# A change to a kernel

A Trainium2 kernel in raw Bass. Each change is traced through the code before it is run; then its result is given, and at the end why.

## The inputs

From the reference program:

~~~python
kernel_name = 'mk_early_fusion_d2_tok_img4096_r4_d87b9f'
~~~

The reference program's inputs, by name, type and shape:

~~~text
x: float32 [16, 128, 64, 2]
txt: float32 [16, 77, 1024]
L0_tok_log_dt: float32 [128, 2]
L0_tok_Lambda: float32 [64, 2]
L0_attn_weight: float32 [1024, 1024]
L0_attn_mask: int32 [1024, 1024]
L0_ffn_w_gate: float32 [512, 1024]
L0_ffn_s_wgate: float32 [512]
L0_ffn_w_up: float32 [512, 1024]
L0_ffn_s_wup: float32 [512]
L0_ffn_w_down: float32 [1024, 512]
L0_ffn_s_wdown: float32 [1024]
L0_ffn_inv_gate: float32 [1024]
L0_ffn_inv_up: float32 [1024]
L0_ffn_inv_inter: float32 [512]
L1_attn_mask: int32 [1024, 1024]
L1_attn_weight: float32 [1024, 1024]
L1_attn_bias: float32 [1024]
L1_ffn_w_up_codes: int32 [2818048]
L1_ffn_w_up_absmax: float32 [44032]
L1_ffn_b_up: float32 [2752]
L1_ffn_w_up_lora_a: float32 [1024, 16]
L1_ffn_w_up_lora_b: float32 [16, 2752]
L1_ffn_w_down_codes: int32 [2818048]
L1_ffn_w_down_absmax: float32 [44032]
L1_ffn_b_down: float32 [1024]
L1_ffn_w_down_lora_a: float32 [2752, 16]
L1_ffn_w_down_lora_b: float32 [16, 1024]
~~~

## The kernel

This version passes the check below. Parts that the changes do not touch are left out, as marked.

~~~python
import math
from contextlib import ExitStack
import numpy as np
import concourse.bass as bass
import concourse.mybir as mybir
F32 = mybir.dt.float32
F16 = mybir.dt.float16
BF16 = mybir.dt.bfloat16
I32 = mybir.dt.int32
ALU = mybir.AluOpType
ACT = mybir.ActivationFunctionType
AX = mybir.AxisListType
P = 128
B, HCH, NST, TXT, D = 16, 128, 64, 77, 1024
TOK_TILES = B * HCH // P
TXT_ROWS = B * TXT
TXT_TILES = -(-TXT_ROWS // P)
TILES = TOK_TILES + TXT_TILES
ROWS = TILES * P
KC = D // P
HALF = 512
# ... lines 22 to 24 left out
HJ = -(-HID // P)
RANK = 16
NFB = 64
TB = 256
BLOCKS = ROWS // TB
XS = 64.0
WS = 1024.0
# ... lines 32 to 47 left out
def semaphores(nc, ctx, prefix):
# ... lines 49 to 57 left out
def mixer(nc, io, h0, keep):
    NA, NB = D // P, P
    G = 16
# ... lines 61 to 63 left out
    with ExitStack() as ctx:
        sb = lambda n, s, d=F32: ctx.enter_context(nc.sbuf_tensor("mix_" + n, s, d))
        sem = semaphores(nc, ctx, "mix_")
# ... lines 67 to 108 left out
        ps = ctx.enter_context(nc.psum_tensor("mix_ps", [P, G, NB], F32))
        loaded, chain, act_done = sem("loaded"), sem("chain"), sem("act_done")
        angle1, angle2, mag2, e2_mag = sem("angle1"), sem("angle2"), sem("mag2"), sem("e2_mag")
        e2_sin, e2_ready, m1_ready, m1u = sem("e2_sin"), sem("e2_ready"), sem("m1_ready"), sem("m1u")
        k_done, k_taken, k_stored, txt_copied = sem("k_done"), sem("k_taken"), sem("k_stored"), sem("txt_copied")
        uv_ready, gchain = sem("uv_ready"), sem("gchain")
        e2_made = sem("e2_made")
# ... lines 116 to 118 left out
        def _(sp):
# ... lines 120 to 123 left out
            nc.sync.dma_start(ldt[:], io["ldt"].unsqueeze(0).to_broadcast([P, 2, HCH])).then_inc(loaded, 16)
            nc.sync.dma_start(cst[:], io["mixc"][:]).then_inc(loaded, 16)
            nc.sync.dma_start(h0[B * HCH:ROWS, :], io["txt"][:]).then_inc(txt_copied, 16)
            with sp.Fori(0, STEPS) as g:
                sp.wait_ge(k_taken, g + 2)
                for a in range(NA):
                    nc.sync.dma_start(h0v[:, bass.ds(g * G, G), a, :], ev[a * B:(a + 1) * B]).then_inc(k_stored, 16)
# ... lines 131 to 133 left out
        def _(dve):
# ... lines 135 to 178 left out
            for i, dst in enumerate((X, Y)):
                yv, kv = U[:, 0:HCH // 2].rearrange("p h c -> p (h c)"), V[:, 0:HCH // 2].rearrange("p h c -> p (h c)")
                d2 = dst.rearrange("p h a -> p (h a)")
                link(v.tensor_tensor(yv.rearrange("p (h a) -> p h a", a=NA), dtn[:].unsqueeze(2).to_broadcast([P, HCH, NA]),
                                     pa[:].unsqueeze(1).to_broadcast([P, HCH, NA]), ALU.mult))
                link(v.tensor_scalar(kv, yv, cst[:, i:i + 1], MAGIC, ALU.add, ALU.add))
                link(v.tensor_scalar(kv, kv, MAGIC, None, ALU.subtract))
                link(v.scalar_tensor_tensor(out=d2, in0=yv, scalar=cst[:, i:i + 1], in1=kv, op0=ALU.add, op1=ALU.subtract))
            v.tensor_tensor(er[:], dre[:].unsqueeze(2).to_broadcast([P, HCH, NA]),
                            pa[:].unsqueeze(1).to_broadcast([P, HCH, NA]), ALU.mult).then_inc(angle1, 1)
# ... lines 189 to 192 left out
            link(v.scalar_tensor_tensor(out=fl(cr[:]), in0=fl(cr[:]), scalar=-2.0, in1=fl(em[:]), op0=ALU.mult, op1=ALU.add))
            link(v.tensor_tensor(ci[:], ex[:], sn[:, 0:2], ALU.mult))
            link(v.tensor_scalar(tmp[:], ci[:, 1], lam[:, 1:2], None, ALU.mult))
            link(v.scalar_tensor_tensor(out=xr[:], in0=cr[:, 1], scalar=lam[:, 0:1], in1=tmp[:], op0=ALU.mult, op1=ALU.subtract))
            link(v.tensor_scalar(tmp[:], ci[:, 1], lam[:, 0:1], None, ALU.mult))
            link(v.scalar_tensor_tensor(out=xi[:], in0=cr[:, 1], scalar=lam[:, 1:2], in1=tmp[:], op0=ALU.mult, op1=ALU.add))
            link(v.tensor_tensor(tmp[:], xr[:], xr[:], ALU.mult))
            link(v.tensor_tensor(mg[:], xi[:], xi[:], ALU.mult))
            link(v.scalar_tensor_tensor(out=mg[:], in0=mg[:], scalar=1e-7, in1=tmp[:], op0=ALU.add, op1=ALU.add))
# ... lines 202 to 204 left out
            link(v.tensor_tensor(fr[:], fr[:], tmp[:], ALU.add))
# ... lines 206 to 208 left out
            link(v.tensor_tensor(fi[:], fi[:], tmp[:], ALU.subtract))
            link(v.tensor_tensor(fi[:], fi[:], mg[:], ALU.mult))
            bc = lambda t: t[:].unsqueeze(2).to_broadcast([P, HCH, B])
            link(v.tensor_tensor(U[:], w[:, 0], bc(fr), ALU.mult))
            link(v.tensor_tensor(tw[:], w[:, 1], bc(fi), ALU.mult))
            link(v.tensor_tensor(U[:], U[:], tw[:], ALU.subtract))
            link(v.tensor_tensor(V[:], w[:, 0], bc(fi), ALU.mult))
            link(v.tensor_tensor(tw[:], w[:, 1], bc(fr), ALU.mult))
            link(v.tensor_tensor(V[:], V[:], tw[:], ALU.add))
# ... lines 218 to 222 left out
            with dve.Fori(0, STEPS) as g:
                hs = bass.ds(g * G, G)
# ... lines 225 to 230 left out
                step(v.tensor_tensor(y2[:], dtn[:, hs].unsqueeze(2).to_broadcast([P, G, NB]),
                                     pb[:].unsqueeze(1).to_broadcast([P, G, NB]), ALU.mult))
                step(v.tensor_scalar(f2(k2), f2(y2), cst[:, 2:3], MAGIC, ALU.add, ALU.add))
                step(v.tensor_scalar(f2(k2), f2(k2), MAGIC, None, ALU.subtract))
                v.scalar_tensor_tensor(out=f2(y2), in0=f2(y2), scalar=cst[:, 2:3], in1=f2(k2),
                                       op0=ALU.add, op1=ALU.subtract).then_inc(angle2, 1)
                dve.wait_ge(k_done, g + 1)
                step(v.tensor_tensor(m2[:], V[:, hs].unsqueeze(2).to_broadcast([P, G, NA, B]),
                                     Y[:, hs].unsqueeze(3).to_broadcast([P, G, NA, B]), ALU.mult))
                dve.wait_ge(m1u, g + 1)
                v.tensor_tensor(m1[:], m1[:], m2[:], ALU.add).then_inc(m1_ready, 1)
                assert c[0] == K
        @blk.scalar
        def _(act):
            act.wait_ge(angle1, 1)
            nc.scalar.activation(sn[:], nt[:], ACT.Sin, scale=TWO_PI)
            nc.scalar.activation(X[:], X[:], ACT.Sin, scale=TWO_PI)
            nc.scalar.activation(Y[:], Y[:], ACT.Sin, scale=TWO_PI)
# ... lines 249 to 251 left out
            with act.Fori(0, STEPS) as g:
# ... lines 253 to 255 left out
                nc.scalar.activation(y2[:], y2[:], ACT.Sin, scale=TWO_PI).then_inc(e2_sin, 1)
                act.wait_ge(k_done, g + 2)
                act.wait_ge(k_stored, g * (NA * 16) + NA * 16)
                nc.scalar.activation(ev[:], ps[:], ACT.Copy).then_inc(k_taken, 1)
        @blk.gpsimd
        def _(pool):
            pool.wait_ge(uv_ready, 1)
            pool.sem_inc(e2_made, 1)
            with pool.Fori(0, STEPS) as g:
                hs = bass.ds(g * G, G)
                pool.wait_ge(e2_made, g + 1)
                nc.gpsimd.tensor_tensor(e2[:], dre[:, hs].unsqueeze(2).to_broadcast([P, G, NB]),
                                        pb[:].unsqueeze(1).to_broadcast([P, G, NB]), ALU.mult).then_inc(mag2, 1)
                pool.wait_ge(k_done, g + 1)
                nc.gpsimd.tensor_tensor(m1[:], U[:, hs].unsqueeze(2).to_broadcast([P, G, NA, B]),
                                        X[:, hs].unsqueeze(3).to_broadcast([P, G, NA, B]), ALU.mult).then_inc(m1u, 1)
# ... lines 272 to 275 left out
        def _(pe):
            pe.sem_inc(k_done, 1)
            with pe.Fori(0, STEPS) as g:
# ... lines 279 to 281 left out
                for h in range(G):
                    last = nc.tensor.matmul(ps[:, h], m1[:, h].rearrange("p a c -> p (a c)"), s2[:, h],
                                            start=True, stop=True)
                last.then_inc(k_done, 1)
def run_steps(eng, tasks):
    lo = min(-off for off, n, _ in tasks)
    hi = max(n - off for off, n, _ in tasks)
    cuts = sorted({c for off, n, _ in tasks for c in (-off, n - off)} | {lo, hi})
    def step(s, active):
        for off, _, do in active:
            do(s + off, (s + off) % 2, (s + off) // 2)
    for a, b in zip(cuts, cuts[1:]):
        active = [x for x in tasks if -x[0] <= a and b <= x[1] - x[0]]
        if a % 2 and a < b:
            step(a, active)
            a += 1
        if (b - a) // 2 >= 2 and a >= 0:
            with eng.Fori(a // 2, b // 2) as i:
                for c in range(2):
                    for off, _, do in active:
                        k, q = divmod(c + off, 2)
                        do(2 * i + (2 * k + q), q, i + k)
            a = b // 2 * 2
        for s in range(a, b):
            step(s, active)
def masked_weights(nc, ctx, name, w_hi, w_lo, w_in, mask_in, ones_blocks, psum, mask, w, phase_sem):
    BW = 32
    NG = D // BW
    part = ctx.enter_context(nc.sbuf_tensor(f"{name}_part", [P, NG], F32))
    on = ctx.enter_context(nc.sbuf_tensor(f"{name}_on", [P, NG], F32))
    sem = lambda n: phase_sem(f"m_{n}")
    loaded, summed, blocks, on_ready, masked, hi_done, lo_done = (
        sem(n) for n in ("w_loaded", "mask_summed", "block_sums", "on_ready", "w_masked", "w_hi_done", "w_lo_done"))
    chunk = lambda t, k: t[:, bass.ds(k, 1), :].rearrange("p o n -> p (o n)")
    def sp_steps(sp):
        sp.sem_inc(lo_done, 1)
        with sp.Fori(0, KC) as k:
            sp.wait_ge(lo_done, k + 1)
            nc.sync.dma_start(mask[:], mask_in[bass.ds(k, 1)].rearrange("o p n -> (o p) n")).then_inc(loaded, 16)
            nc.sync.dma_start(w[:], w_in[bass.ds(k, 1)].rearrange("o p n -> (o p) n")).then_inc(loaded, 16)
    def dve_steps(dve):
        with dve.Fori(0, KC) as k:
            dve.wait_ge(loaded, 32 * k + 32)
            nc.vector.tensor_reduce(part[:], mask[:].rearrange("p (g i) -> p g i", i=BW), AX.X, ALU.add).then_inc(summed, 1)
            dve.wait_ge(blocks, k + 1)
            nc.vector.tensor_scalar(on[:], psum[:, 0:NG], 0.0, WS, ALU.is_gt, ALU.mult).then_inc(on_ready, 1)
            dve.wait_ge(on_ready, k + 1)
            wv = w[:].rearrange("p (g i) -> p g i", i=BW)
            nc.vector.tensor_tensor(wv, wv, on[:].unsqueeze(2).to_broadcast([P, NG, BW]), ALU.mult).then_inc(masked, 1)
            dve.wait_ge(hi_done, k + 1)
            nc.vector.tensor_tensor(chunk(w_lo, k), w[:], chunk(w_hi, k), ALU.subtract).then_inc(lo_done, 1)
    def act_steps(act):
        with act.Fori(0, KC) as k:
            act.wait_ge(masked, k + 1)
            nc.scalar.activation(chunk(w_hi, k), w[:], ACT.Copy).then_inc(hi_done, 1)
    def pe_steps(pe):
        with pe.Fori(0, KC) as k:
            pe.wait_ge(summed, k + 1)
            nc.tensor.matmul(psum[:, 0:NG], ones_blocks[:], part[:], start=True, stop=True).then_inc(blocks, 1)
    return sp_steps, dve_steps, act_steps, pe_steps, lo_done
def projection(nc, io, keep, layer, h_in, h_out, w_in, mask_in, bias_in, codes_in, absmax_in, la_in, lb_in,
               wq_out, is_up, xt_out):
    ident, ones_blocks = keep
    NU, NR = HJ, 6 if xt_out is not None else 4
    with ExitStack() as ctx:
        nm = f"pj{layer}_"
        sb = lambda n, s, d=F32: ctx.enter_context(nc.sbuf_tensor(nm + n, s, d))
        pb = lambda n, s, d=F32: ctx.enter_context(nc.psum_tensor(nm + n, s, d))
        sem = semaphores(nc, ctx, nm)
        two = lambda n, s, d=F32: [sb(f"{n}{i}", s, d) for i in range(2)]
        w_hi, w_lo = sb("w_hi", [P, KC, D], F16), sb("w_lo", [P, KC, D], F16)
        hring = sb("hring", [P, NR, D])
        xn = sb("xn", [P, D])
        xh, xl = two("xh", [P, D], F16), two("xl", [P, D], F16)
        xth, xtl = two("xth", [P, KC, P], F16), two("xtl", [P, KC, P], F16)
        st, mv = two("st", [P, 12]), two("mv", [P, 5])
        mhalf = sb("mhalf", [P, 1])
        bias = sb("bias", [P, D])
# ... lines 360 to 381 stand in the diff
        (lora_zero, lora_hi, lora_parts, pow_const, stats, aggr, var_ready, rstd_ready, xn_ready, hi_ready, lo_ready,
         transposed, xt_ready, mm_done, out_ready, biased, u_ready, rise_lines, fall_lines, rise_part, rise_ready,
         fall_part, fall_ready, shape_ready, scaled, lora_done, wfull, w_hi_ready, w_lo_ready) = (sem(n) for n in (
# ... lines 385 to 393 stand in the diff
        h = lambda i, q: hring[:, bass.ds((i % (NR // 2)) * 2 + q, 1), :].rearrange("p o d -> p (o d)")
        DESCALE = 1.0 / (XS * WS)
        SL = math.sqrt(WS)
        @blk.sync
        def _(sp):
            nc.sync.dma_start(offs[:], io["nf4_offs"][:]).then_inc(consts, 16)
            sp.wait_ge(lora_zero, 1)
            for g in range(3):
                nc.sync.dma_start(la[32 * g:32 * g + RANK], la_in[:]).then_inc(consts, 16)
                nc.sync.dma_start(lb[32 * g:32 * g + RANK], lb_in[:]).then_inc(consts, 16)
            if bias_in is not None:
                nc.sync.dma_start(bias[:], bias_in.unsqueeze(0).to_broadcast([P, D])).then_inc(consts, 16)
            mw[0](sp)
            sp.wait_ge(mw[4], KC + 1)
            for q in range(2):
                sp.sem_inc(h_stored[q], 16 * (NR // 2))
                sp.sem_inc(h_loaded[q], 16)
            def load_rows(t, q, i):
                sp.wait_ge(h_stored[q], 16 * i + 16)
# ... lines 413 to 424 stand in the diff
                else:
                    sp.wait_ge(xn4_ready, t + 1)
                sp.wait_ge(h_stored[q], 16 * i + 16 * (NR // 2))
                nc.sync.dma_start(h_out[bass.ds(t * P, P), :], h(i, q)).then_inc(h_stored[q], 16)
            def store_weights(t, q, i):
                sp.wait_ge(w_lo_ready, t + 2)
# ... lines 431 to 438 stand in the diff
                sp.wait_ge(w_stored[q], 16 * (1 + NU // 2))
                if xt_out is not None:
                    sp.wait_ge(x_stored[q], 16 * (1 + TILES // 2))
# ... lines 442 to 449 stand in the diff
            dve.wait_ge(lora_parts, 1)
            v.tensor_tensor(lah[32:48], la[32:48], lah[32:48], ALU.subtract)
            v.tensor_tensor(lbh[64:80], lb[64:80], lbh[64:80], ALU.subtract).then_inc(lora_parts, 1)
            mw[1](dve)
# ... lines 454 to 460 stand in the diff
            if xt_out is not None:
                dve.sem_inc(lo4_ready, 1)
            def moments(t, q, src, st, mv, s_stats, s_aggr, s_var):
                v.memset(mv[q][:, 4:5], 0.0)
                for half in range(2):
                    last = v.bn_stats(st[q][:, 6 * half:6 * half + 6], src[:, HALF * half:HALF * (half + 1)])
                last.then_inc(s_stats, 1)
                dve.wait_ge(s_stats, t + 1)
                v.memset(mv[q][:, 4:5], 0.0)
                v.bn_aggr(mv[q][:, 0:2], st[q][:]).then_inc(s_aggr, 1)
                dve.wait_ge(s_aggr, t + 1)
                v.tensor_scalar(mv[q][:, 2:3], mv[q][:, 1:2], EPS, XS ** -2, ALU.add, ALU.mult).then_inc(s_var, 1)
            def row_moments(t, q, i):
                dve.wait_ge(h_loaded[q], 16 * i + 32)
                moments(t, q, h(i, q), st, mv, stats, aggr, var_ready)
            def normalise(t, q, i):
                dve.wait_ge(rstd_ready, t + 1)
                dve.wait_ge(lo_ready, t + 1)
                v.tensor_scalar(xn[:], h(i, q), mv[q][:, 0:1], mv[q][:, 3:4], ALU.subtract, ALU.mult).then_inc(xn_ready, 1)
            def low_part(t, q, i):
                dve.wait_ge(hi_ready, t + 1)
# ... lines 482 to 511 stand in the diff
                for half in range(2):
                    cols = h(i, q)[:, HALF * half:HALF * (half + 1)]
                    last = v.scalar_tensor_tensor(out=cols, in0=pO[q][:, half], scalar=DESCALE, in1=cols,
                                                  op0=ALU.mult, op1=ALU.add)
                last.then_inc(out_ready, 1)
            def moments4(t, q, i):
                dve.wait_ge(out_ready, t + 3)
                moments(t, q, h(i, q), st4, mv4, stats4, aggr4, var4)
            def normalise4(t, q, i):
                dve.wait_ge(rstd4, t + 1)
                dve.wait_ge(lo4_ready, t + 1)
                v.tensor_scalar(xn4[:], h(i, q), mv4[q][:, 0:1], mv4[q][:, 3:4], ALU.subtract, ALU.mult).then_inc(xn4_ready, 1)
            def low_part4(t, q, i):
# ... lines 525 to 547 stand in the diff
                act.sem_inc(w_stored[q], 16)
            def copy_transposed(t, q, i):
                act.wait_ge(transposed, t + 3)
                act.wait_ge(mm_done, t + 1)
                A(xth[q][:], pT[0][:], ACT.Copy)
                A(xtl[q][:], pT[1][:], ACT.Copy).then_inc(xt_ready, 1)
            def high_part(t, q, i):
# ... lines 555 to 572 stand in the diff
                A(wq[q][:, 0], wf[:], ACT.Copy).then_inc(w_hi_ready, 1)
            def high_part4(t, q, i):
                act.wait_ge(xn4_ready, t + 1)
                act.wait_ge(transposed4, t + 1)
                A(xh4[:], xn4[:], ACT.Copy).then_inc(hi4_ready, 1)
# ... lines 578 to 589 stand in the diff
            G.memset(mhalf[:], -0.5).then_inc(pow_const, 1)
            pool.wait_ge(pow_const, 1)
            pool.wait_ge(mw[4], KC + 1)
            def inverse_root(t, q, i):
                pool.wait_ge(var_ready, t + 1)
                G.tensor_tensor(mv[q][:, 3:4], mv[q][:, 2:3], mhalf[:], ALU.pow).then_inc(rstd_ready, 1)
            def inverse_root4(t, q, i):
# ... lines 597 to 615 stand in the diff
            mw[3](pe)
            pe.wait_ge(mw[4], KC + 1)
            pe.wait_ge(lora_parts, 2)
            pe.sem_inc(transposed, 2)
            pe.sem_inc(mm_done, 2)
            if xt_out is not None:
                pe.sem_inc(transposed4, 1)
            def turn(src_hi, src_lo):
                for k in range(KC):
                    nc.tensor.transpose(pT[0][:, k], src_hi[:, k * P:(k + 1) * P], ident[:])
                for k in range(KC):
                    last = nc.tensor.transpose(pT[1][:, k], src_lo[:, k * P:(k + 1) * P], ident[:])
                return last
            def transpose_rows(t, q, i):
                pe.wait_ge(lo_ready, t + 2)
# ... lines 631 to 636 stand in the diff
                pe.wait_ge(xt_ready, min(t + 5, TILES) + 1 if isinstance(t, int) else t + 6)
                turn(xh4, xl4).then_inc(transposed4, 1)
            def product(q, half):
                cols = slice(HALF * half, HALF * (half + 1))
                for k in range(KC):
                    for n, (a, b) in enumerate(((xth, w_hi), (xth, w_lo), (xtl, w_hi))):
                        last = mm(pO[q][:, half], a[q][:, k], b[:, k, cols],
                                  start=(k == 0 and n == 0), stop=(k == KC - 1 and n == 2))
                return last
            def first_half(t, q, i):
                pe.wait_ge(xt_ready, t + 2)
                pe.wait_ge(out_ready, t + 1)
                product(q, 0)
            def lora(t, q, i):
                pe.wait_ge(wfull, t + 1)
                if is_up:
                    for k in range(KC):
                        last = mm(pL[:, k // 4, (k % 4) * P:(k % 4 + 1) * P], lah[:, k * P:(k + 1) * P],
                                  lbh[:, bass.ds(t * P, P)], start=True, stop=True)
                else:
                    for half in range(2):
                        last = mm(pL[:, half], lah[:, bass.ds(t * P, P)], lbh[:, HALF * half:HALF * (half + 1)],
                                  start=True, stop=True)
                last.then_inc(lora_done, 1)
            def second_half(t, q, i):
                product(q, 1).then_inc(mm_done, 1)
            run_steps(pe, [(1, TILES, transpose_rows)] + [(-3, TILES, transpose_rows4)] * (xt_out is not None)
                      + [(0, TILES, first_half), (0, NU, lora), (0, TILES, second_half)])
def swiglu(nc, io, ident, h_in, h_out):
    NR = 8
    with ExitStack() as ctx:
        nm = "ff_"
        sb = lambda n, s, d=F32: ctx.enter_context(nc.sbuf_tensor(nm + n, s, d))
        pb = lambda n, s, d=F32: ctx.enter_context(nc.psum_tensor(nm + n, s, d))
        sem = semaphores(nc, ctx, nm)
        two = lambda n, s, d=F32: [sb(f"{n}{i}", s, d) for i in range(2)]
        hring = sb("hring", [P, NR, D])
        stage = [sb(f"stage{i}", [P, 8 * FI]) for i in range(3)]
        wg, wu, wd = sb("wg", [P, KC, FI], F16), sb("wu", [P, KC, FI], F16), sb("wd", [P, FC, D], F16)
        sg, su, sd = sb("sg", [P, FI]), sb("su", [P, FI]), sb("sd", [P, D])
        ig, iu, ii = sb("ig", [P, D]), sb("iu", [P, D]), sb("ii", [P, FI])
        mhalf = sb("mhalf", [P, 1])
        st, mv = two("st", [P, 12]), two("mv", [P, 5])
        xb = two("xb", [P, D], BF16)
        xsg, xsu = two("xsg", [P, D]), two("xsu", [P, D])
        am = two("am", [P, 2])
        scring = sb("scring", [P, 4, 2])
        sc, iv = two("sc", [P, 2]), two("iv", [P, 2])
        tg, tu = sb("tg", [P, D]), sb("tu", [P, D])
        qg, qu = two("qg", [P, D], F16), two("qu", [P, D], F16)
        qgT, quT = two("qgT", [P, KC, P], F16), two("quT", [P, KC, P], F16)
        gs, us, sl = sb("gs", [P, FI]), sb("us", [P, FI]), sb("sl", [P, FI])
        inter, ib, xi, ti = sb("inter", [P, FI]), sb("ib", [P, FI], BF16), sb("xi", [P, FI]), sb("ti", [P, FI])
        qi, qiT = sb("qi", [P, FI], F16), sb("qiT", [P, FC, P], F16)
        ami, sci, ivi = two("ami", [P, 1]), two("sci", [P, 1]), two("ivi", [P, 1])
        y = sb("y", [P, D])
        pTg, pTu, pTi = pb("pTg", [P, KC, P], F16), pb("pTu", [P, KC, P], F16), pb("pTi", [P, FC, P], F16)
        pG, pU, pD = pb("pG", [P, HALF]), pb("pU", [P, HALF]), pb("pD", [P, 2, HALF])
        h_loaded = [sem(f"h_loaded{i}") for i in range(2)]
        h_stored = [sem(f"h_stored{i}") for i in range(2)]
        w_loaded = [sem(f"w_loaded{i}") for i in range(3)]
        names = ("consts w_ready pow_const stats aggr var_ready rstd_ready xb_ready xsg_ready xsu_ready amax_u amax_g scale "
                 "scale_inv tg_ready tu_ready q_ready turned qT_ready gate_up gate_s up_s silu_ready inter_ready clipped "
                 "xi_ready amax_i scale_i scale_i_inv ti_ready qi_ready turned_i qiT_ready down y_ready out_ready"
                 ).split()
        S = dict(zip(names, (sem(n) for n in names)))
        h = lambda i, q: hring[:, bass.ds((i % (NR // 2)) * 2 + q, 1), :].rearrange("p o d -> p (o d)")
        def scale_of(i, q):
            return scring[:, bass.ds((i % 2) * 2 + q, 1), :].rearrange("p o n -> p (o n)")
        blk = ctx.enter_context(nc.Block())
        N_CONST = 6
        @blk.sync
        def _(sp):
# ... lines 710 to 712 left out
            for dst, src in ((sg, "sg"), (su, "su"), (sd, "sd"), (ig, "ig"), (iu, "iu"), (ii, "ii")):
                nc.sync.dma_start(dst[:], io[src].unsqueeze(0).to_broadcast([P, dst.shape[1]])).then_inc(S["consts"], 16)
# ... lines 715 to 717 left out
            def load_rows(t, q, i):
                sp.wait_ge(h_stored[q], 16 * i + 16)
                sp.wait_ge(h_loaded[q], 16 * i + 16)
                nc.sync.dma_start(h(i, q), h_in[bass.ds(t * P, P), :]).then_inc(h_loaded[q], 16)
            def store_rows(t, q, i):
                sp.wait_ge(S["out_ready"], t + 2)
                sp.wait_ge(h_stored[q], 16 * i + 16 * (NR // 2))
                nc.sync.dma_start(h_out[bass.ds(t * P, P), :], h(i, q)).then_inc(h_stored[q], 16)
            run_steps(sp, [(4, TILES, load_rows), (-3, TILES, store_rows)])
            for q in range(2):
                sp.wait_ge(h_stored[q], 16 * (NR // 2 + TILES // 2))
        @blk.vector
        def _(dve):
# ... lines 731 to 744 left out
            def moments(t, q, i):
                dve.wait_ge(h_loaded[q], 16 * i + 32)
                for half in range(2):
                    last = v.bn_stats(st[q][:, 6 * half:6 * half + 6], h(i, q)[:, HALF * half:HALF * (half + 1)])
                last.then_inc(S["stats"], 1)
# ... lines 750 to 753 left out
                v.tensor_scalar(mv[q][:, 2:3], mv[q][:, 1:2], EPS, None, ALU.add).then_inc(S["var_ready"], 1)
            def normalise(t, q, i):
                dve.wait_ge(S["rstd_ready"], t + 1)
                dve.wait_ge(S["xsu_ready"], t + 1)
                v.tensor_scalar(xb[q][:], h(i, q), mv[q][:, 0:1], mv[q][:, 3:4], ALU.subtract, ALU.mult).then_inc(S["xb_ready"], 1)
# ... lines 759 to 768 left out
            def scales(t, q, i):
# ... lines 770 to 772 left out
                v.tensor_scalar(sc[q][:], am[q][:], 1.0 / QMAX, 1e-8, ALU.mult, ALU.max).then_inc(S["scale"], 1)
                dve.wait_ge(S["scale"], t + 1)
                v.reciprocal(iv[q][:], sc[q][:]).then_inc(S["scale_inv"], 1)
            def quantise(t, q, i):
                dve.wait_ge(S["tg_ready"], t + 3)
                dve.wait_ge(S["turned"], t + 1)
                v.tensor_scalar(qg[q][:], tg[:], MAGIC, QMAX, ALU.subtract, ALU.min)
                dve.wait_ge(S["tu_ready"], t + 3)
                v.tensor_scalar(qu[q][:], tu[:], MAGIC, QMAX, ALU.subtract, ALU.min).then_inc(S["q_ready"], 1)
# ... lines 782 to 805 left out
            def quantise_inter(t, q, i):
                dve.wait_ge(S["ti_ready"], t + 2)
                dve.wait_ge(S["turned_i"], t + 1)
                v.tensor_scalar(qi[:], ti[:], MAGIC, QMAX, ALU.subtract, ALU.min).then_inc(S["qi_ready"], 1)
# ... lines 810 to 823 left out
        def _(act):
            A = nc.scalar.activation
            for n, dst in enumerate((wg, wu, wd)):
                act.wait_ge(w_loaded[n], 16)
                last = A(dst.rearrange("p k n -> p (k n)"), stage[n][:], ACT.Copy)
            last.then_inc(S["w_ready"], 1)
# ... lines 830 to 833 left out
            def to_integers(t, q, i):
                act.wait_ge(S["scale_inv"], t + 1)
                act.wait_ge(S["q_ready"], t + 1)
                A(tg[:], xsg[q][:], ACT.Copy, scale=iv[q][:, 0:1], bias=MAGIC).then_inc(S["tg_ready"], 1)
                A(tu[:], xsu[q][:], ACT.Copy, scale=iv[q][:, 1:2], bias=MAGIC).then_inc(S["tu_ready"], 1)
            def silu(t, q, i):
                act.wait_ge(S["gate_s"], t + 2)
                act.wait_ge(S["inter_ready"], t + 1)
                A(sl[:], gs[:], ACT.Silu).then_inc(S["silu_ready"], 1)
            def to_integers_inter(t, q, i):
                act.wait_ge(S["scale_i_inv"], t + 1)
                act.wait_ge(S["qi_ready"], t + 1)
                A(ti[:], xi[:], ACT.Copy, scale=ivi[q][:], bias=MAGIC).then_inc(S["ti_ready"], 1)
            run_steps(act, [(-2, TILES, to_integers_inter), (2, TILES, to_integers), (-1, TILES, silu)])
        @blk.gpsimd
        def _(pool):
            G = nc.gpsimd
            G.memset(mhalf[:], -0.5).then_inc(S["pow_const"], 1)
# ... lines 852 to 857 left out
            def inverse_root(t, q, i):
                pool.wait_ge(S["var_ready"], t + 1)
                G.tensor_tensor(mv[q][:, 3:4], mv[q][:, 2:3], mhalf[:], ALU.pow).then_inc(S["rstd_ready"], 1)
            def smooth_up(t, q, i):
# ... lines 862 to 864 left out
                G.tensor_tensor(xsu[q][:], xb[q][:], iu[:], ALU.mult).then_inc(S["xsu_ready"], 1)
            def gate_times_up(t, q, i):
# ... lines 867 to 869 left out
                G.tensor_tensor(inter[:], sl[:], us[:], ALU.mult).then_inc(S["inter_ready"], 1)
            def smooth_inter(t, q, i):
                pool.wait_ge(S["clipped"], t + 2)
                pool.wait_ge(S["ti_ready"], t + 1)
                G.tensor_tensor(xi[:], ib[:], ii[:], ALU.mult).then_inc(S["xi_ready"], 1)
            def add_rows(t, q, i):
                pool.wait_ge(S["y_ready"], t + 2)
                G.tensor_tensor(h(i, q), h(i, q), y[:], ALU.add).then_inc(S["out_ready"], 1)
# ... lines 878 to 880 left out
        def _(pe):
# ... lines 882 to 887 left out
            def turn(t, q, i):
                pe.wait_ge(S["q_ready"], t + 2)
                pe.wait_ge(S["qT_ready"], t + 1)
                for src, dst in ((qg, pTg), (qu, pTu)):
                    for k in range(KC):
                        last = nc.tensor.transpose(dst[:, k], src[q][:, k * P:(k + 1) * P], ident[:])
                last.then_inc(S["turned"], 1)
            def turn_inter(t, q, i):
                pe.wait_ge(S["qi_ready"], t + 2)
                pe.wait_ge(S["qiT_ready"], t + 1)
                for k in range(FC):
                    last = nc.tensor.transpose(pTi[:, k], qi[:, k * P:(k + 1) * P], ident[:])
                last.then_inc(S["turned_i"], 1)
            def gate_and_up(t, q, i):
# ... lines 902 to 906 left out
                for k in range(KC):
                    last = mm(pU[:], quT[q][:, k], wu[:, k], start=(k == 0), stop=(k == KC - 1))
                last.then_inc(S["gate_up"], 1)
            def down_product(t, q, i):
                pe.wait_ge(S["qiT_ready"], t + 2)
                pe.wait_ge(S["y_ready"], t + 1)
                for half in range(2):
                    for k in range(FC):
                        last = mm(pD[:, half], qiT[:, k], wd[:, k, HALF * half:HALF * (half + 1)],
                                  start=(k == 0), stop=(k == FC - 1))
                last.then_inc(S["down"], 1)
            run_steps(pe, [(1, TILES, turn), (-2, TILES, turn_inter), (0, TILES, gate_and_up), (-2, TILES, down_product)])
def nf4_forward(nc, io, h_in, out, xt_in, wup_in, wdn_in):
    TT = TB // P
    with ExitStack() as ctx:
        nm = "nf_"
        sb = lambda n, s, d=F32: ctx.enter_context(nc.sbuf_tensor(nm + n, s, d))
        pb = lambda n, s, d=F32: ctx.enter_context(nc.psum_tensor(nm + n, s, d))
        sem = semaphores(nc, ctx, nm)
# ... lines 926 to 935 left out
        consts = sem("consts_loaded")
        up_loaded, dn_loaded = ([sem(f"{n}_loaded{i}") for i in range(2)] for n in ("up", "dn"))
        xt_loaded = [sem(f"xt_loaded{i}") for i in range(2)]
        hr_loaded = [sem(f"hr_loaded{i}") for i in range(2 * TT)]
        hr_stored = [sem(f"hr_stored{i}") for i in range(2 * TT)]
        up_done, relu_ready, hi_ready, lo_ready, down_done, y_done, biased, y_out, bias_ready = (sem(n) for n in (
# ... lines 942 to 945 left out
        def _(sp):
            nc.sync.dma_start(bu[:], io["bu"][:]).then_inc(consts, 16)
            nc.sync.dma_start(bd[:], io["bd"].unsqueeze(0).to_broadcast([P, D])).then_inc(consts, 16)
# ... lines 949 to 955 left out
            def load_rows(first, u):
                nc.sync.dma_start(hr[:, u], rows(h_in, first, u)).then_inc(hr_loaded[u], 16)
            load_x(0, 0)
            for j in range(HJ):
                for dst, src, done in ((wup, wup_in, up_loaded[j % 2]), (wdn, wdn_in, dn_loaded[j % 2])):
                    if j >= 2:
                        sp.wait_ge(done, 16 * (j // 2))
                    flat = "p s k n -> p (s k n)" if dst is wup else "p s n -> p (s n)"
                    nc.sync.dma_start(dst[:, j].rearrange(flat), src[j * P:(j + 1) * P, :]).then_inc(done, 16)
# ... lines 965 to 967 left out
            def next_x(b, q, i):
                first, = first_rows(b + 2, 1)
# ... lines 970 to 985 left out
        def _(act):
            act.sem_inc(relu_ready, 2)
            act.sem_inc(hi_ready, 1)
            with act.Fori(0, BLOCKS * HJ // 2) as n:
                for q in range(2):
# ... lines 991 to 998 left out
                    nc.scalar.activation(x2h[q][:], r[:], ACT.Copy).then_inc(hi_ready, 1)
        @blk.vector
        def _(dve):
# ... lines 1002 to 1005 left out
            def bias_column(j, q):
                v.tensor_scalar(bj[q][:], bu[:, bass.ds(j, 1)], HS, None, ALU.mult).then_inc(bias_ready, 1)
            def low_part(c, q, next_j):
                dve.wait_ge(hi_ready, c + 2)
                v.tensor_tensor(x2l[q][:], r[:], x2h[q][:], ALU.subtract).then_inc(lo_ready, 1)
                bias_column(next_j, q)
            def take_output(b):
                dve.wait_ge(y_done, b + 1)
                for u in range(2 * TT):
                    dve.wait_ge(biased, 2 * TT * b + u + 1)
                    v.scalar_tensor_tensor(out=hr[:, u], in0=pY[u // 2][u % 2][:], scalar=1.0 / (HS * WS),
                                           in1=hr[:, u], op0=ALU.mult, op1=ALU.add).then_inc(y_out, 1)
# ... lines 1018 to 1035 left out
        def _(pool):
            pool.wait_ge(consts, 32)
            with pool.Fori(0, BLOCKS) as b:
                for u in range(2 * TT):
                    pool.wait_ge(hr_loaded[u], 16 * b + 16)
                    nc.gpsimd.tensor_tensor(hr[:, u], hr[:, u], bd[:, HALF * (u % 2):HALF * (u % 2 + 1)],
                                            ALU.add).then_inc(biased, 1)
        @blk.tensor
        def _(pe):
            mm = nc.tensor.matmul
            pe.sem_inc(down_done, 2)
            def up(b, j, i, q, par):
                pe.wait_ge(relu_ready, HJ * b + j + 1)
                pe.wait_ge(up_loaded[q], 16 * i + 16)
                for k in range(KC):
                    for n, (w, x) in enumerate(((0, 0), (1, 0), (0, 1))):
                        last = mm(pU[q][:, 0:TB].rearrange("p (s n) -> p s n", n=P),
                                  wup[:, bass.ds(j, 1), w, k].rearrange("p o n -> p (o n)"), xt[:, par, :, x, k],
                                  start=(k == 0 and n == 0), stop=(k == KC - 1 and n == 2))
                last.then_inc(up_done, 1)
            def down(b, j, i, q, first=False, final=False):
# ... lines 1057 to 1060 left out
                for s in range(TT):
                    for n, (x, w) in enumerate(((x2h, 0), (x2h, 1), (x2l, 0))):
                        for half in range(2):
                            last = mm(pY[s][half][:], x[q][:, s * P:(s + 1) * P],
                                      wdn[:, bass.ds(j, 1), w, HALF * half:HALF * (half + 1)].rearrange("p o n -> p (o n)"),
                                      start=(first and n == 0), stop=(final and n == 2))
                last.then_inc(down_done, 1)
# ... lines 1068 to 1089 left out
def constants(nc, io, ident, ones_blocks, ident32):
    with ExitStack() as ctx:
        loaded = semaphores(nc, ctx, "const_")("loaded")
        blk = ctx.enter_context(nc.Block())
        @blk.sync
        def _(sp):
            nc.sync.dma_start(ident32[:], io["ident"][:]).then_inc(loaded, 16)
            nc.sync.dma_start(ones_blocks[:], io["ones_blocks"][:]).then_inc(loaded, 16)
# ... lines 1098 to 1102 left out
def build(nc, io, out):
# ... lines 1104 to 1107 left out
    with ExitStack() as ctx:
        ident = ctx.enter_context(nc.sbuf_tensor("ident", [P, P], F16))
        ones_blocks = ctx.enter_context(nc.sbuf_tensor("ones_blocks", [P, P], F32))
        with nc.sbuf_tensor("ident32", [P, P], F32) as ident32:
# ... lines 1112 to 1119 left out
def kernel(**a):
# ... lines 1121 to 1123 left out
    A = {k: np.asarray(v) for k, v in a.items()}
# ... lines 1125 to 1171 left out
~~~

## The check

Each version is built for the chip and then run in the instruction-level simulator with its race detector on. The run must end, and the outputs must be finite and agree with the reference within bounds. A version can fail by a data race, a semaphore race, a deadlock, NaN or inf, wrong values, a read of memory that it has not written, or a refusal by the build. The simulator fills memory that was never written with NaN and refuses most reads of bytes that still belong to an earlier tile.

## Change 1, to the kernel above

~~~diff
--- before.py
+++ after.py
@@ -360,22 +360,24 @@
         pT = [pb(f"pT{i}", [P, KC, P], F16) for i in range(2)]
         pO = [pb(f"pO{i}", [P, 2, HALF]) for i in range(2)]
         pL = pb("pL", [P, 2, HALF])
-        codes, amax, u = two("codes", [P, D], I32), two("amax", [P, D]), two("u", [P, D])
-        ln = [sb(f"ln{i}", [P, D]) for i in range(8)]
+        codes, amax, u = sb("codes", [P, D], I32), two("amax", [P, D]), two("u", [P, D], F16)
+        lines_buf = sb("lines", [P, 2, 8, D])
+        ln = [[lines_buf[:, q, k] for k in range(8)] for q in range(2)]
         offs = sb("offs", [P, 8])
         wf = sb("wf", [P, D])
         wq = two("wq", [P, 2, D], F16)
         lw, rw = (D, HJ * P) if is_up else (HJ * P, D)
         LK = 64 + RANK
-        la, lah = sb("la", [LK, lw]), sb("lah", [LK, lw], F16)
-        lb, lbh = sb("lb", [LK, rw]), sb("lbh", [LK, rw], F16)
+        lah, lbh = sb("lah", [LK, lw], F16), sb("lbh", [LK, rw], F16)
+        la, lb = (lines_buf[0:LK, q].rearrange("p k n -> p (k n)")[:, 0:n] for q, n in ((0, lw), (1, rw)))
         if xt_out is not None:
             xn4, xh4, xl4 = sb("xn4", [P, D]), sb("xh4", [P, D], F16), sb("xl4", [P, D], F16)
             xt4 = two("xt4", [P, 2, KC, P], F16)
             st4, mv4 = two("st4", [P, 12]), two("mv4", [P, 5])
         h_loaded = [sem(f"h_loaded{i}") for i in range(2)]
         h_stored = [sem(f"h_stored{i}") for i in range(2)]
-        c_loaded = [sem(f"codes_loaded{i}") for i in range(2)]
+        c_loaded = sem("codes_loaded")
+        a_loaded = [sem(f"absmax_loaded{i}") for i in range(2)]
         w_stored = [sem(f"nf4_stored{i}") for i in range(2)]
         x_stored = [sem(f"x4_stored{i}") for i in range(2)]
         consts = sem("consts_loaded")
@@ -385,9 +387,9 @@
             "lora_zero lora_hi lora_parts pow_const stats aggr var_ready rstd_ready xn_ready hi_ready lo_ready "
             "transposed xt_ready mm_done out_ready biased u_ready rise_lines fall_lines rise_part rise_ready "
             "fall_part fall_ready shape_ready scaled lora_done wfull w_hi_ready w_lo_ready").split())
-        (stats4, aggr4, var4, rstd4, xn4_ready, hi4_ready, lo4_ready, transposed4, xt4_ready) = (sem(n) for n in (
-            "stats4 aggr4 var4 rstd4 xn4_ready hi4_ready lo4_ready transposed4 xt4_ready").split())
-        mw = masked_weights(nc, ctx, nm + "m", w_hi, w_lo, w_in, mask_in, ones_blocks, pL[:, 0], codes[0], amax[0], sem)
+        (stats4, aggr4, var4, rstd4, xn4_ready, hi4_ready, lo4_ready, transposed4, xt4_ready, xt4_low_ready) = (sem(n) for n in (
+            "stats4 aggr4 var4 rstd4 xn4_ready hi4_ready lo4_ready transposed4 xt4_ready xt4_low_ready").split())
+        mw = masked_weights(nc, ctx, nm + "m", w_hi, w_lo, w_in, mask_in, ones_blocks, pL[:, 0], codes, amax[0], sem)
         blk = ctx.enter_context(nc.Block())
         rise, fall = nf4_lines()
         n_const = 1 + 6 + (bias_in is not None)
@@ -413,12 +415,13 @@
                 sp.wait_ge(h_loaded[q], 16 * i + 16)
                 nc.sync.dma_start(h(i, q), h_in[bass.ds(t * P, P), :]).then_inc(h_loaded[q], 16)
             def load_codes(t, q, i):
-                sp.wait_ge(u_ready, t + 1)
+                sp.wait_ge(u_ready, t + 2)
+                nc.sync.dma_start(codes[:], codes_in[bass.ds(t * P, P), :]).then_inc(c_loaded, 16)
+            def load_absmax(t, q, i):
                 sp.wait_ge(scaled, t + 1)
-                nc.sync.dma_start(codes[q][:], codes_in[bass.ds(t * P, P), :]).then_inc(c_loaded[q], 16)
                 for s in range(2):
                     nc.sync.dma_start(amax[q][NFB * s:NFB * (s + 1)],
-                                      absmax_in[bass.ds(t * 2 + s, 1), :].to_broadcast([NFB, D])).then_inc(c_loaded[q], 16)
+                                      absmax_in[bass.ds(t * 2 + s, 1), :].to_broadcast([NFB, D])).then_inc(a_loaded[q], 16)
             def store_rows(t, q, i):
                 if xt_out is None:
                     sp.wait_ge(out_ready, t + 3)
@@ -431,8 +434,9 @@
                 nc.sync.dma_start(wq_out[bass.ds(t * P, P), :], wq[q].rearrange("p s n -> p (s n)")).then_inc(w_stored[q], 16)
             def store_x(t, q, i):
                 sp.wait_ge(xt4_ready, t + 6)
+                sp.wait_ge(xt4_low_ready, t + 6)
                 nc.sync.dma_start(xt_out[bass.ds(t * P, P), :], xt4[q].rearrange("p s k n -> p (s k n)")).then_inc(x_stored[q], 16)
-            run_steps(sp, [(-1 if xt_out is None else -3, TILES, store_rows), (3, TILES, load_rows), (2, NU, load_codes), (-1, NU, store_weights)]
+            run_steps(sp, [(-1 if xt_out is None else -3, TILES, store_rows), (3, TILES, load_rows), (2, NU, load_codes), (1, NU, load_absmax), (-2, NU, store_weights)]
                       + ([(-3, TILES, store_x)] if xt_out is not None else []))
             for q in range(2):
                 sp.wait_ge(h_stored[q], 16 * (NR // 2 + TILES // 2))
@@ -442,8 +446,8 @@
         @blk.vector
         def _(dve):
             v = nc.vector
-            v.memset(la[:], 0.0)
-            v.memset(lb[:], 0.0).then_inc(lora_zero, 1)
+            v.memset(la, 0.0)
+            v.memset(lb, 0.0).then_inc(lora_zero, 1)
             dve.wait_ge(lora_hi, 1)
             v.tensor_scalar(la[32:48], la[32:48], SL, None, ALU.mult)
             v.tensor_scalar(lb[64:80], lb[64:80], SL, None, ALU.mult).then_inc(lora_parts, 1)
@@ -454,7 +458,7 @@
             dve.sem_inc(lo_ready, 1)
             dve.sem_inc(u_ready, 2)
             dve.sem_inc(scaled, 2)
-            dve.sem_inc(shape_ready, 1)
+            dve.sem_inc(shape_ready, 2)
             dve.sem_inc(wfull, 1)
             dve.sem_inc(w_lo_ready, 1)
             dve.sem_inc(out_ready, 2)
@@ -482,30 +486,30 @@
                 dve.wait_ge(transposed, t + 1)
                 v.tensor_tensor(xl[q][:], xn[:], xh[q][:], ALU.subtract).then_inc(lo_ready, 1)
             def centre_codes(t, q, i):
-                dve.wait_ge(c_loaded[q], 48 * i + 48)
+                dve.wait_ge(c_loaded, 16 * t + 16)
                 dve.wait_ge(rise_lines, t + 1)
                 dve.wait_ge(fall_lines, t + 1)
-                v.tensor_scalar(u[q][:], codes[q][:], -7.0, None, ALU.add).then_inc(u_ready, 1)
+                v.tensor_scalar(u[q][:], codes[:], -7.0, None, ALU.add).then_inc(u_ready, 1)
             def rising(t, q, i):
+                ln_q = ln[q]
                 dve.wait_ge(rise_lines, t + 3)
-                v.tensor_tensor(ln[2][:], ln[2][:], ln[3][:], ALU.add)
-                v.tensor_tensor(ln[0][:], ln[0][:], ln[1][:], ALU.add).then_inc(rise_part, 1)
+                v.tensor_tensor(ln_q[2], ln_q[2], ln_q[3], ALU.add)
+                v.tensor_tensor(ln_q[0], ln_q[0], ln_q[1], ALU.add).then_inc(rise_part, 1)
                 dve.wait_ge(rise_part, t + 1)
-                v.tensor_tensor(ln[0][:], ln[0][:], ln[2][:], ALU.add).then_inc(rise_ready, 1)
+                v.tensor_tensor(ln_q[0], ln_q[0], ln_q[2], ALU.add).then_inc(rise_ready, 1)
             def unpack(t, q, i):
+                ln_q = ln[q]
                 dve.wait_ge(rise_ready, t + 1)
                 dve.wait_ge(fall_ready, t + 1)
-                v.tensor_tensor(ln[0][:], ln[0][:], ln[4][:], ALU.subtract).then_inc(shape_ready, 1)
-                dve.wait_ge(shape_ready, t + 2)
+                v.tensor_tensor(ln_q[0], ln_q[0], ln_q[4], ALU.subtract).then_inc(shape_ready, 1)
+                dve.wait_ge(shape_ready, t + 3)
                 dve.wait_ge(w_lo_ready, t + 1)
-                v.tensor_tensor(wf[:], ln[0][:], amax[q][:], ALU.mult).then_inc(scaled, 1)
+                dve.wait_ge(a_loaded[q], 32 * i + 32)
+                v.tensor_tensor(wf[:], ln_q[0], amax[q][:], ALU.mult).then_inc(scaled, 1)
                 dve.wait_ge(scaled, t + 3)
                 dve.wait_ge(lora_done, t + 1)
                 v.scalar_tensor_tensor(out=wf[:], in0=wf[:], scalar=WS, in1=pL.rearrange("p a n -> p (a n)"),
                                        op0=ALU.mult, op1=ALU.add).then_inc(wfull, 1)
-            def weight_low(t, q, i):
-                dve.wait_ge(w_hi_ready, t + 1)
-                v.tensor_tensor(wq[q][:, 1], wf[:], wq[q][:, 0], ALU.subtract).then_inc(w_lo_ready, 1)
             def add_rows(t, q, i):
                 dve.wait_ge(mm_done, t + 3)
                 dve.wait_ge(biased if bias_in is not None else xn_ready, t + 1)
@@ -525,23 +529,27 @@
                 dve.wait_ge(hi4_ready, t + 1)
                 dve.wait_ge(transposed4, t + 1)
                 v.tensor_tensor(xl4[:], xn4[:], xh4[:], ALU.subtract).then_inc(lo4_ready, 1)
+            def copy_transposed4(t, q, i):
+                dve.wait_ge(transposed4, t + 2)
+                dve.wait_ge(x_stored[q], 16 * i + 16)
+                v.tensor_copy(xt4[q][:, 1], pT[1][:]).then_inc(xt4_low_ready, 1)
             more = xt_out is not None
-            run_steps(dve, [(2, TILES, row_moments)] + [(-2, TILES, moments4)] * more
-                      + [(-1, NU, unpack), (2, TILES, normalise)] + [(-2, TILES, normalise4)] * more
-                      + [(-1, TILES, add_rows), (1, NU, centre_codes), (0, NU, rising), (2, TILES, low_part)] + [(-2, TILES, low_part4)] * more
-                      + [(-1, NU, weight_low)])
+            run_steps(dve, [(2, TILES, row_moments), (-1, NU, rising), (2, TILES, normalise), (-1, TILES, add_rows)]
+                      + [(-2, TILES, moments4)] * more + [(-1, NU, unpack), (1, NU, centre_codes), (2, TILES, low_part)]
+                      + [(-2, TILES, normalise4), (-2, TILES, low_part4), (-3, TILES, copy_transposed4)] * more)
         @blk.scalar
         def _(act):
             A = nc.scalar.activation
             act.wait_ge(consts, 16 * n_const)
-            A(lah[:], la[:], ACT.Copy, scale=SL)
-            A(lbh[:], lb[:], ACT.Copy, scale=SL).then_inc(lora_hi, 1)
+            A(lah[:], la, ACT.Copy, scale=SL)
+            A(lbh[:], lb, ACT.Copy, scale=SL).then_inc(lora_hi, 1)
             mw[2](act)
             act.sem_inc(xt_ready, 1)
             act.sem_inc(rise_lines, 2)
             act.sem_inc(fall_lines, 2)
             if xt_out is not None:
                 act.sem_inc(xt4_ready, 5)
+                act.sem_inc(xt4_low_ready, 5)
                 for q in range(2):
                     act.sem_inc(x_stored[q], 16)
             for q in range(2):
@@ -555,18 +563,18 @@
                 act.wait_ge(xn_ready, t + 1)
                 act.wait_ge(transposed, t + 1)
                 A(xh[q][:], xn[:], ACT.Copy).then_inc(hi_ready, 1)
-            def lines(t, q, side, first, done):
+            def lines(q, side, first, done):
                 for k, (slope, _) in enumerate(side):
-                    last = A(ln[first + k][:], u[q][:], ACT.Relu, scale=slope,
+                    last = A(ln[q][first + k], u[q][:], ACT.Relu, scale=slope,
                              bias=offs[:, first + k:first + k + 1])
                 last.then_inc(done, 1)
             def rise_side(t, q, i):
+                act.wait_ge(scaled, t + 1)
+                lines(q, rise, 0, rise_lines)
+            def fall_side(t, q, i):
                 act.wait_ge(u_ready, t + 3)
-                act.wait_ge(scaled, t + 2)
-                lines(t, q, rise, 0, rise_lines)
-            def fall_side(t, q, i):
                 act.wait_ge(shape_ready, t + 1)
-                lines(t, q, fall, 4, fall_lines)
+                lines(q, fall, 4, fall_lines)
             def weight_high(t, q, i):
                 act.wait_ge(wfull, t + 2)
                 act.wait_ge(w_stored[q], 16 * i + 16)
@@ -578,12 +586,10 @@
             def copy_transposed4(t, q, i):
                 act.wait_ge(transposed4, t + 2)
                 act.wait_ge(x_stored[q], 16 * i + 16)
-                A(xt4[q][:, 0], pT[0][:], ACT.Copy)
-                A(xt4[q][:, 1], pT[1][:], ACT.Copy).then_inc(xt4_ready, 1)
+                A(xt4[q][:, 0], pT[0][:], ACT.Copy).then_inc(xt4_ready, 1)
             more = xt_out is not None
-            run_steps(act, [(1, TILES, copy_transposed)] + [(-3, TILES, copy_transposed4)] * more
-                      + [(0, NU, fall_side), (-1, NU, weight_high), (2, TILES, high_part)] + [(-2, TILES, high_part4)] * more
-                      + [(0, NU, rise_side)])
+            run_steps(act, [(1, TILES, copy_transposed), (0, NU, fall_side), (2, TILES, high_part), (0, NU, rise_side),
+                            (-1, NU, weight_high)] + [(-3, TILES, copy_transposed4), (-2, TILES, high_part4)] * more)
         @blk.gpsimd
         def _(pool):
             G = nc.gpsimd
@@ -597,19 +603,23 @@
                 pool.wait_ge(var4, t + 1)
                 G.tensor_tensor(mv4[q][:, 3:4], mv4[q][:, 2:3], mhalf[:], ALU.pow).then_inc(rstd4, 1)
             def falling(t, q, i):
+                ln_q = ln[q]
                 pool.wait_ge(fall_lines, t + 3)
-                G.tensor_tensor(ln[6][:], ln[6][:], ln[7][:], ALU.add)
-                G.tensor_tensor(ln[4][:], ln[4][:], ln[5][:], ALU.add).then_inc(fall_part, 1)
+                G.tensor_tensor(ln_q[6], ln_q[6], ln_q[7], ALU.add)
+                G.tensor_tensor(ln_q[4], ln_q[4], ln_q[5], ALU.add).then_inc(fall_part, 1)
                 pool.wait_ge(fall_part, t + 1)
-                G.tensor_tensor(ln[4][:], ln[4][:], ln[6][:], ALU.add).then_inc(fall_ready, 1)
+                G.tensor_tensor(ln_q[4], ln_q[4], ln_q[6], ALU.add).then_inc(fall_ready, 1)
+            def weight_low(t, q, i):
+                pool.wait_ge(w_hi_ready, t + 1)
+                G.tensor_tensor(wq[q][:, 1], wf[:], wq[q][:, 0], ALU.subtract).then_inc(w_lo_ready, 1)
             def add_bias(t, q, i):
                 pool.wait_ge(xn_ready, t + 1)
                 G.tensor_tensor(h(i, q), h(i, q), bias[:], ALU.add).then_inc(biased, 1)
             if bias_in is not None:
                 pool.wait_ge(consts, 16 * n_const)
             more = xt_out is not None
-            run_steps(pool, [(2, TILES, inverse_root)] + [(-2, TILES, inverse_root4)] * more
-                      + [(0, NU, falling)] + [(1, TILES, add_bias)] * (bias_in is not None))
+            run_steps(pool, [(2, TILES, inverse_root), (-2, NU, weight_low)] + [(-2, TILES, inverse_root4)] * more
+                      + [(1, TILES, add_bias)] * (bias_in is not None) + [(0, NU, falling)])
         @blk.tensor
         def _(pe):
             mm = nc.tensor.matmul
@@ -631,6 +641,7 @@
                 pe.wait_ge(xt_ready, t + 1)
                 if xt_out is not None:
                     pe.wait_ge(xt4_ready, t + 1)
+                    pe.wait_ge(xt4_low_ready, t + 1)
                 turn(xh[q], xl[q]).then_inc(transposed, 1)
             def transpose_rows4(t, q, i):
                 pe.wait_ge(lo4_ready, t + 2)
~~~

### Trace

1. Hunks in order.
 - Buffers: `codes` becomes single, `u` becomes F16, `ln` becomes two sets of 8 inside `lines_buf` [P,2,8,D]. `la`/`lb` become views of `lines_buf[0:80, 0/1]`. `c_loaded` becomes one semaphore, `a_loaded` a pair.
 - Semaphores: `xt4_low_ready` added; masked weights use `codes`.
 - SP: `load_codes` waits `u_ready, t+2`; new `load_absmax` at offset 1; `store_x` gets one more wait; `store_weights` moves from -1 to -2.
 - DVE: memsets on views, `shape_ready` seed 2, `rising` to -1, `weight_low` removed, `copy_transposed4` added, reordered list.
 - ACT: `lines` per set, the `u_ready` wait moved from `rise_side` to `fall_side`, `scaled` in `rise_side` now t+1, list reordered.
 - Pool: `weight_low` at -2, list reordered. PE: one added wait.

2. Space. Per partition, `codes` frees 4096 bytes, `u` goes from 8192 to 4096, `ln` grows from 32768 to 65536, and `la`+`lb` vanish: 4*(lw+rw), with lw=1024 and rw=HJ*128. HID is unseen. Growth is 32768-8192-4096-4*rw. With HJ*128 of 2816 to 4096, that is 20480-11264=9216 down to 4096. The total cannot be formed because several lines are left out. The view `[:, 0:n]` of 8192 columns holds lw and rw if HJ*P<=8192, which is likely.

3. Views. `lines_buf[0:LK, q].rearrange("p k n -> p (k n)")[:, 0:n]` is an AP, so `la[32:48]` slices partitions and `v.memset(la, 0.0)` takes an AP. `mw[0]` uses `codes` as a mask buffer in I32 where formerly `codes[0]` was the same dtype; the operand is a [P,D] tensor either way. Whoever writes `lines_buf` next must follow the readers of `la`/`lb`: ACT's `A(lah[:], la...)`, then DVE's subtractions incrementing `lora_parts`. ACT's first `lines` needs `u_ready, t+3` = 3 in `fall_side`, which runs after `centre_codes` on DVE at step -1, after the subtracts in DVE order. Is DVE completion of `lbh` covered? `mw[1]` waits on chains and `u_ready` is DVE's own later increment. VectorE order is strict FIFO by the Trainium skill's VectorE page, and a later same-engine increment follows completed earlier ones.

4. `u_ready` counts. Seed 2. `centre_codes` t raises it to t+3. `load_codes` t at step t-2 waits t+2: t=0 needs 2 (seed), t=1 needs 3, which is centre 0. Centre 0 is at DVE step -1; load 1 at SP step -1. `codes` is single, so load t+1 follows the read of t. `c_loaded` waits 16t+16 with one DMA in flight: load t+1 issues only after centre t, which waited load t. But the first `codes` load also follows `mw` use: SP waits `mw[4], KC+1`, the last DVE chunk. Closed.

5. Reuse of `u[q]`. Centre t writes `u[q]`, last read by lines of t-2. Its waits are `rise_lines, t+1` and `fall_lines, t+1`, seed 2; lines t-2 raise to t+1. Closed. `u` in F16 holds codes minus 7, integers exact. ACT reads F16 and computes in fp32.

6. Reuse of `ln[q]`. `fall_side` t writes `ln[q][4..7]`, whose last readers are `falling` t-2 and `unpack` t-2 (`ln_q[4]`). It waits `shape_ready, t+1`; seed 2, unpack t raises to t+3, so unpack t-2 gives t+1. `falling` t-2 precedes via `fall_ready`. `rise_side` t writes `ln[q][0..3]`; `ln_q[0]` is last read by the scaled multiply of unpack t-2. `scaled` seed 2, unpack t gives t+3; wait t+1 is unpack t-2. `rising` t-2 precedes. `rise_side` has no `u_ready` wait: `fall_side` t precedes it on ACT in the same step and waited t+3. Closed.
 `rising` waits `rise_lines, t+3`; `unpack` waits `shape_ready, t+3`, its own increment. `rise_ready, t+1` and `fall_ready, t+1` presume seed 0, as before. Closed.

7. absmax. `load_absmax` t at step t-1 writes `amax[q]`, waits `scaled, t+1` = unpack t-2 complete. `a_loaded[q]` gets 32 per use, wait 32i+32. Both DMAs share a semaphore, but the next pair on the same q is issued only after unpack t-2 consumed them. First use of `amax[0]` follows `mw` as SP waited. Closed.

8. `wf`. Written by unpack t, read by `weight_high` (ACT) and `weight_low` (Pool). Unpack t waits `w_lo_ready, t+1`, seed 1, so weight_low t-1. Weight_low t-1 waited `w_hi_ready, t`, so weight_high t-1 is done. `weight_high` t waits `wfull, t+2` with seed 1; `w_stored` 16i+16. Pool's `weight_low` writes `wq[q][:,1]` after `w_hi_ready`, which itself followed the store. Pool operands are SBUF. `store_weights` waits `w_lo_ready, t+2` at step t+2. Pool input `wf`: covered transitively. F16 output on Pool is an ordinary write.

9. The schedule for deadlock. At step s the orders are: DVE: row_moments s+2, rising s-1, normalise s+2, add_rows s-1, moments4 s-2, unpack s-1, centre s+1, low_part s+2, normalise4 s-2, low_part4 s-2, copy4 s-3. ACT: copy_transposed s+1, fall s, high s+2, rise s, weight_high s-1, copy4 s-3, high4 s-2. Pool: root s+2, weight_low s-2, root4 s-2, bias s+1, falling s. PE: transpose s+1, transpose4 s-3, first s, lora s, second s.
 - ACT fall s needs centre s (DVE step s-1) and unpack s-2 (step s-1). Rise s needs unpack s-2. Unpack s-1 needs weight_low s-2 (Pool step s), which needs weight_high s-2 (ACT step s-1), which needs unpack s-2 at DVE s-1.
 - ACT high s+2 precedes rise and needs xn_ready from normalise s+2, before which DVE has rising s-1, whose lines come from ACT step s-1. Closed.
 - weight_high s-1 on ACT step s needs unpack s-1 in DVE step s, preceded by add_rows s-1 and moments4 s-2. moments4 needs `out_ready`, from add_rows s-2. Add_rows s-1 waits `mm_done, t+3`, second half s-1, and PE step s-1 lora.

10. PE `lora` t waits `wfull, t+1`, seed 1: unpack t-1, DVE step t. PE second s comes after lora s. add_rows s-1 needs second s-1 in PE step s-1, preceded by lora s-1, needing unpack s-2, DVE step s-1. Closed. `normalise` waits `lo_ready`; low_part s+2 needs high s+2 and `transposed, s+3`, seed 2, so transpose of s, PE step s-1. Add_rows waits `biased` t+1, Pool step earlier.
 - Pool: weight_low s-2 precedes bias s+1 and falling s; it needs weight_high s-2 from ACT step s-1. root4 s-2 needs var4 from moments4 s-2, DVE step s, preceded by add_rows s-1: bias s-1 is from Pool step s-2. Closed. Unpack s-1 needs fall_ready s-1, Pool step s-1, before root4 s-2. Closed. bias s+1 waits `xn_ready`, normalise s+1 of step s-1.
 - Bias s+1 in Pool follows root4, hence add_rows s-1; it is used by add_rows s+1. No cycle.

11. xt4 chain. DVE normalise4 s-2 needs rstd4 (Pool step s). low_part4 s-2 waits `hi4_ready, t+1`: high4 s-2 on ACT step s, last in the list, after copy4 s-3. ACT copy4 s-3 needs `transposed4, t+2`, seed 1, so transpose4 s-3 in PE step s. That needs `xt_ready, t+6` with t=s-3, i.e. s+3; seed 1 and copy_transposed s+1 gives s+3 in ACT step s. Closed. transpose_rows s+1 on PE precedes; it waits `xt4_ready, t+1` = s+2, seed 5, copy4 s-4 gives s+2, ACT step s-1. Low: seed 5, same, DVE copy4 s-4 at step s-1. Both read pT before it is rewritten.
 - `xh4` written by high4 s-2 waits `transposed4, s-1` = transpose4 s-3. Closed. `xt4_low_ready` is seeded by ACT: `act.sem_inc(xt4_low_ready, 5)`, while DVE increments it later. Could DVE raise it before the seed? Its first copy4 waits PE, which waits `xt_ready` seeded earlier and `xt4_ready`; transpose_rows 0 waits `xt4_low_ready, 1`, so the seed precedes. DVE copy4 also waits `x_stored` 16, seeded after by ACT; sem_incs go in ACT order.
 - Tail: the `min(t+5, TILES)+1` case of the transposes stands, and the DVE and ACT lists reach step TILES+2.

12. PSUM. DVE reads `pT[1]`, ACT `pT[0]`; each [P,8,128] F16 fills one 2 KiB bank, so they differ. ACT's `copy_transposed` s+1 reads pT[1] before transpose4 overwrites, by `xt_ready`. `x_stored[q]` is waited from DVE and ACT at 16i+16; store_x raises it only after both. A 2-byte read from PSUM is legal per the Trainium skill's PSUM page.

13. Moved DVE neighbours. moments4 s-2 now follows add_rows s-1; `out_ready, t+3` with t=s-2 is s+1, seed 2, add_rows s-2. `pow` on Pool is unchanged. hring slots: moments4 and normalise4 read h(s-2) before store_rows s-3's successor; store waits `xn4_ready`, t=s-3, from the previous step. load_rows s+3 follows store s-3 with NR=6, SP order: store s-3 first. Closed.
 Tail of weights: NU versus TILES ranges differ, but each list is clipped. Final drain waits `w_stored` 16*(1+NU//2).

14. Weighing. No order gap or cycle appears. The riskiest new access is ACT's `lines` overwriting `ln[q]`, closed by `act.wait_ge(scaled, t + 1)` and `act.wait_ge(shape_ready, t + 1)`. The residue is SBUF space and unseen lines. The forecast is a pass.

Verdict before the run: it passes the check (chance of passing: 77 in 100).

### Result

The version failed with a data race.

~~~text
PsumBankConflict: PSUM bank conflict (core 0): PE WRITE(pj1_pT1) and the earlier DVE READ(pj1_pT1) both use PSUM bank 1, partitions 0-31, and nothing orders them: the earlier instruction is DVE instruction #1888 and engine PE is only synchronized with DVE instructions through #1887.
Prior Instruction I-4561 : DVE TensorCopy wait:S[pj1_x4_stored1]>=176 out=[dt.float16@pj1_xt41_set+1024:[[2048, 128], [1, 1024]]] in=[dt.float16@pj1_pT1_set:[[1024, 128], [1, 1024]]]  update:S[pj1_xt4_low_ready]++1
Current Instruction I-5869 :  PE Matmult out=[dt.float16@pj1_pT1_set:[[1024, 128], [1, 128]]] in=[dt.float16@ident_set:[[128, 128], [1, 128]], dt.float16@pj1_xl4_set:[[1024, 128], [1, 128]]] start_tensor_calc=True stop_tensor_calc=True is_transpose=True tile_size=(128, 128) tile_position=(0, 0) 
~~~

## Trying a fix

The prior DVE copy waits `x_stored[1]` >= 176 = 16*10+16, so it is `copy_transposed4` of tile 21, reading `pT[1]`. The PE write reads `xl4`: `transpose_rows4` of tile 22, at step 25. TILES is 26, so `transpose_rows`, whose `xt4_low_ready` wait covers this copy in earlier steps, ended at step 24. In the tail `transpose_rows4` has only `lo4_ready` for DVE. At DVE step 24 the new list runs `low_part4` 22 (#1887), then `copy_transposed4` 21 (#1888), so `lo4_ready` misses the copy. Moving that read from ACT to DVE set it off; ACT's copy still precedes `high_part4` 22. PE needs copy t-1: seed 5 plus t is t+5. Waiting at the write covers tiles 22 to 25 and keeps the DVE order.

~~~diff
--- before.py
+++ after.py
@@ -647,4 +647,5 @@
                 pe.wait_ge(lo4_ready, t + 2)
                 pe.wait_ge(xt_ready, min(t + 5, TILES) + 1 if isinstance(t, int) else t + 6)
+                pe.wait_ge(xt4_low_ready, t + 5)
                 turn(xh4, xl4).then_inc(transposed4, 1)
             def product(q, half):
~~~

Tile 0 passes on the seed of 5. In the steady steps the count equals the one `transpose_rows` has already waited for. In the tail, copy t-1 stands in DVE step t+2 and needs `transpose_rows4` t-1 of PE step t+2, before the new wait, so no cycle forms. No memory is added. ACT's `pT[0]` read stays covered by `hi4_ready` and `lo4_ready`. The remaining risk is a later fault that the stop hid. Chance of passing: 90 in 100.

The patched version passed the check.

The run confirms the missing edge: the check passes with one wait added, though the patched version was not run on a chip. The wait cures the fault. Up to step 24 it repeats what `transpose_rows` has already asked for, so it binds only in the tail, for tiles 22 to 25. All of the change stays.

## Why change 1 failed

A wait for an increment on a compute instruction orders that engine's compute instructions up to the increment in its queue, and what that engine had itself waited for by then, but nothing that stands after the increment. So each writer of `pT` needs an edge behind both readers. Before the change both copies stood on ACT ahead of `high_part4`, and `hi4_ready` followed by `lo4_ready` carried them into the tail.

A chip is exposed too (not run): the copy can read overwritten data, and the Trainium skill's PSUM page says overlapping TensorE and VectorE access to one bank and quadrant raises an error.

The trace in hindsight. Step 11 went wrong: "Both read pT before it is rewritten." It tested only `transpose_rows`, the first of two writers of `pT`, and closed the second through `xt_ready` alone. "The `min(t+5, TILES)+1` case of the transposes stands" passed over the end, where no `transpose_rows` remains to carry the wait. Step 9 had already listed "normalise4 s-2, low_part4 s-2, copy4 s-3" on DVE; reading off which of those `lo4_ready` covers would have shown the copy behind the increment.

Step 12 checked that the halves use different banks, and it checked the rewrite of `pT[1]` by transpose4 only against ACT's `copy_transposed`, not against the new DVE copy. Step 3 credits the VectorE page with strict FIFO; the TensorE and PSUM pages state it, and the VectorE page warns against relying on order alone for a same-engine read after write. Step 14's "No order gap or cycle appears" is wrong about the gap, for the same reason; there was no cycle.

To carry over. When a buffer's reader moves to another engine, check every later writer of that buffer for an edge from the reader's new place in its queue, and recheck at the last trips, where a neighbouring task that carried the wait has ended.
